# A change to a kernel

A Trainium2 kernel in raw Bass. Each change is traced through the code before it is run; then its result is given, and at the end why.

## The inputs

The reference program's inputs, by name, type and shape:

~~~text
L0_attn_x: float32 [2, 1024, 128]
L0_attn_miu_x: float32 [1, 1, 128]
L0_attn_lambda_: float32 [5, 1, 1, 128]
L0_attn_A_lora: float32 [128, 160]
L0_attn_B_lora: float32 [5, 32, 128]
L0_attn_td_miu: float32 [1, 1, 128]
L0_attn_td_A: float32 [128, 64]
L0_attn_td_B: float32 [64, 128]
L0_attn_u: float32 [2, 64]
L0_attn_Wr: float32 [128, 128]
L0_attn_Wk: float32 [128, 128]
L0_attn_Wv: float32 [128, 128]
L0_attn_Wg: float32 [128, 128]
L0_attn_Wo: float32 [128, 128]
L0_attn_gn_gamma: float32 [128]
L0_attn_gn_beta: float32 [128]
L0_ffn_router_w: float32 [128, 16]
L0_ffn_w1: float32 [16, 128, 256]
L0_ffn_b1: float32 [16, 256]
L0_ffn_w2: float32 [16, 256, 128]
L0_ffn_b2: float32 [16, 128]
L0_c: float32 [2, 128]
L0_wmod: float32 [128, 768]
L1_attn_Wq: float32 [128, 512]
L1_attn_Wk: float32 [128, 512]
L1_attn_Wv: float32 [128, 512]
L1_attn_Wo: float32 [512, 128]
L1_ffn_gate_w: float32 [8, 128]
L1_ffn_w1: float32 [8, 128, 704]
L1_ffn_w2: float32 [8, 704, 128]
L1_ffn_w3: float32 [8, 128, 704]
L1_c: float32 [2, 128]
L1_wmod: float32 [128, 768]
~~~

## The kernel

This version passes the check below. Parts that the changes do not touch are left out, as marked.

~~~python
from contextlib import ExitStack
import numpy as np
import concourse.bass as bass
from concourse import mybir
F32 = mybir.dt.float32
I32 = mybir.dt.int32
U32 = mybir.dt.uint32
ALU = mybir.AluOpType
ACT = mybir.ActivationFunctionType
AX = mybir.AxisListType
P = 128
BATCH, SEQ, C = 2, 1024, 128
CHUNKS = SEQ // P
# ... lines 14 to 51 left out
def shape_constants():
# ... lines 53 to 55 left out
    parts["ident"] = (row == col)
# ... lines 57 to 82 left out
CONST_AT, _ = shape_constants()
CONST_COLS = max(b for _, b in CONST_AT.values())
def bass_adaln_stack(nc, t, out):
    ctx = ExitStack()
    with ctx:
# ... lines 88 to 91 left out
        const = sb("const", [P, CONST_COLS])
        def cst(name):
            a, b = CONST_AT[name]
            return const[:, a:b]
# ... lines 96 to 102 left out
        bank = [quad[:, i, :] for i in range(4)]
        bank.append(None)
        pair = ctx.enter_context(nc.psum_tensor("pair", [P, 1024], F32))
        bank[4] = ctx.enter_context(nc.psum_tensor("bank6", [P, 512], F32))
# ... lines 107 to 109 left out
        s_w1 = sem("s_w1")
# ... lines 111 to 135 left out
        W0T = {n: sb(n, shape) for n, (shape, _) in rwkv_parameters(t).items()}
        halves = [pair[:, 0:512], pair[:, 512:1024]]
        wall = sb("wall", [P, E0, W0])
        with nc.cleanup_on_exit():
            rwkv_phase(nc, t, const, x_sb, x_bc, eps_pow, mod_col, mod_row, bank, pair, cst, W0T, mv0, rstd0, W1, s_w1,
                       s_w2, sbw, h_all, blank, s_fill, router, s_router, gate, s_gate,
                       wall, s_wall, mx0, oh0, idf0, ends0, slot0, s_sent0)
        with nc.sbuf_tensor("hT_all", [P, TILES, P], F32) as hT_all:
            with nc.cleanup_on_exit():
                expert_phase(nc, t, const, bank + halves, cst, wall, s_wall, h_all, ends0, s_sent0, mx0,
                             gate, gate_rows, s_gate, yt, weight, slot0, s_back)
                layer1_phase(nc, t, const, x_sb, x_bc, eps_pow, sbw[:, 1], mod_col, mod_row, quad, bank, pair, cst,
                             hT_all, W1, s_w1, s_w2, s_fill, gate_rows, yt, weight, slot0, s_back, wall, h_all,
# ... lines 149 to 166 left out
def rwkv_phase(nc, t, const, x_sb, x_bc, eps_pow, mod_col, mod_row, bank, pair, cst, W0T, mv, rstd, W1, s_w1, s_w2,
               sbw_all, h_all, blank, s_fill, router, s_router, gate, s_gate1, wall, s_wall, mx, oh, idf, ends,
               slot, s_sent):
    with ExitStack() as ctx:
# ... lines 171 to 189 left out
        FIRST, NEXT, REST = (0, 1), (1, 4), (4, CHUNKS)
# ... lines 191 to 195 left out
        N = BATCH * P
# ... lines 197 to 254 left out
        s_ktT = sem("s_ktT")
        s_ktm = sem("s_ktm")
        s_kv = sem("s_kv")
        s_cross = sem("s_cross")
# ... lines 259 to 306 left out
        def _(sp):
# ... lines 308 to 310 left out
            sp.dma_start(const[:, 0:2 * P], t["const"][:, 0:2 * P]).then_inc(s_ident, 16)
# ... lines 312 to 316 left out
            sp.dma_start(const[:, 2 * P:], t["const"][:, 2 * P:]).then_inc(s_const, 16)
# ... lines 318 to 322 left out
            for n in "qkv":
                sp.dma_start(W1[n][:, :], t["L1_attn_W" + n]).then_inc(s_w1, 16)
            turned_wo = t["L1_attn_Wo"].rearrange("(j p) n -> p j n", p=P)
            sp.dma_start(W1["o"][HL_DIM:P, :, :], turned_wo[0:P - HL_DIM]).then_inc(s_w1, 16)
            sp.dma_start(W1["o"][0:HL_DIM, :, :], turned_wo[P - HL_DIM:P]).then_inc(s_w1, 16)
# ... lines 328 to 360 left out
        def _(dve):
# ... lines 362 to 430 left out
            def front():
# ... lines 432 to 449 left out
                dve.memset(bank[5][:, N:2 * N], 0.0).then_inc(s_cross, 1)
# ... lines 451 to 506 left out
            def one_hot(k):
                tiles, at, count = span(k)
# ... lines 509 to 511 left out
                dve.tensor_tensor(oh[:, at, :], cst("iota16")[:, None, :].to_broadcast([P, count, E0]),
                                  idf[:, at, None].to_broadcast([P, count, E0]), ALU.is_equal).then_inc(s_roh, 1)
            def place_of(k):
                tiles, at, count = span(k)
                full_k, over_k = (cst("full16"), cst("to_over16")) if k == 0 else (full_at, to_over)
                ranked = bank[3 if k == 0 else 1][:, 0:(count + 1) * E0].rearrange("p (c e) -> p c e", e=E0)
                here = slice(0, count + 1)
                dve.wait_ge(s_rank, k + 1)
                dve.wait_ge(s_next, 4 * k)
                dve.scalar_tensor_tensor(out=new_i[:, :], in0=ranked[:, count, :], scalar=float(P), in1=full_k[:, :],
                                         op0=ALU.add, op1=ALU.subtract).then_inc(s_place, 1)
                dve.tensor_tensor(beyond[:, here, :], ranked, full_k[:, None, :].to_broadcast([P, count + 1, E0]),
# ... lines 524 to 535 left out
                dve.tensor_tensor(shift[:, here, :], beyond[:, here, :],
                                  delta[:, None, :].to_broadcast([P, count + 1, E0]), ALU.mult).then_inc(s_place, 1)
# ... lines 538 to 540 left out
                dve.tensor_tensor(places[:, at, :], target[:, 0:count, :], oh[:, at, :], ALU.mult).then_inc(s_place, 1)
                dve.wait_ge(s_place, k * 10 + 9)
                dve.tensor_reduce(slotf[:, at], places[:, at, :], AX.X, ALU.add).then_inc(s_place, 1)
            def next_of(k):
                tiles, at, count = span(k)
                full_k = cst("full16") if k == 0 else full_at
                dve.scalar_tensor_tensor(out=grown[:, :], in0=new[:, k, 1:], scalar=float(P), in1=shift[:, count, :],
# ... lines 548 to 635 left out
        def _(pool):
# ... lines 637 to 645 left out
            def deviations(c0, c1):
                pool.wait_ge(s_var, BATCH * c1)
                count = 2 * ((FIRST, NEXT, REST).index((c0, c1)))
                pool.tensor_scalar(rstd_bc[:, :, c0:c1], mv_bc[:, :, c0:c1, 1], LN_EPS, None, ALU.add).then_inc(s_rstd, 1)
                pool.wait_ge(s_rstd, count + 1)
# ... lines 651 to 752 left out
        def _(act):
# ... lines 754 to 830 left out
                    if m:
                        act.wait_ge(s_r, i * LEVELS + m)
                        act.wait_ge(s_k, i * LEVELS + m)
                        act.wait_ge(s_rc, i * 2 * LEVELS + 2 * m)
                    act.activation(halves(rl[m + 1], m)[:, :, 0], halves(rl[m], m)[:, :, 0],
                                   ACT.Copy).then_inc(s_rc, 1)
                    act.activation(halves(kl[m + 1], m)[:, :, 1], halves(kl[m], m)[:, :, 1],
                                   ACT.Copy).then_inc(s_rc, 1)
                    if prepare and m == 0:
                        modulate(i + 1)
                    if i >= 2 and m == 0:
                        take_h(i - 2)
                    if tail and m == 1:
                        scale_heads(i - 1, 1 - q)
                    if i >= 2 and m == 2:
                        take_logits(i - 2)
                    if prepare and m == 3:
                        lora_tanh(i + 1)
                    if m == 4:
                        doubled(i, q, rls, rd, 1)
                    if m == 5:
                        doubled(i, q, kls, kd, 0)
                if prepare:
                    act.wait_ge(s_ktT, i + 1)
                    act.activation(ktm[:, :, :], bank[4][:, 0:N].rearrange("p (b n) -> p b n", b=BATCH),
                                   ACT.Copy).then_inc(s_ktm, 1)
                    decay_tanh(i + 1)
                    take_k_v(i + 1, 1 - q)
                scores = pair[:, :].rearrange("p (u n) -> p u n", u=4)
                act.wait_ge(s_leaf, i * 5 + 5)
                act.activation(att[0:64, :, 64:128], scores[0:64, :, 160:224], ACT.Copy).then_inc(s_off, 1)
                act.activation(att[0:32, :, 32:64], scores[0:32, :, 224:256], ACT.Copy).then_inc(s_off, 1)
                act.activation(att[64:96, :, 96:128], scores[64:96, :, 224:256], ACT.Copy).then_inc(s_off, 1)
                if prepare:
                    take_decay_r_g(i + 1, 1 - q)
                if i + 2 < CHUNKS:
                    norm(i + 2)
            def take_last_but_one(n, q):
                take_h(n - 1)
            def take_last(n, q):
                take_h(n)
            steps(act, front, step, (take_last_but_one, scale_heads, take_last))
        @block.tensor
        def _(pe):
            def columns(layer):
                pe.wait_ge(s_wmod[layer], 16)
                for n in range(2):
                    at = layer * 4 + n * 2
                    last = pe.matmul(bank[3][:, at:at + 2], wmod[:, layer, n * C:(n + 1) * C], silu_c[:, layer, :],
                                     start=True, stop=True)
                last.then_inc(s_cols, 1)
            def rows(layer, parts, out):
                for k, part in enumerate(parts):
                    for b in range(BATCH):
                        at = (k * 2 + b) * C
                        last = pe.matmul(out[:, at:at + C], silu_c[:, layer, b:b + 1].to_broadcast([P, P]),
                                         wmod[:, layer, part * C:(part + 1) * C], start=True, stop=True)
                last.then_inc(s_rows, 1)
            def transpose_x(n):
                pe.wait_ge(s_xn, n * BATCH + BATCH)
                for b in range(BATCH):
                    last = pe.transpose(bank[1][:, b * P:(b + 1) * P], xn[:, b, :], cst("ident"))
                last.then_inc(s_xt, 1)
            def lora(n):
                pe.wait_ge(s_xm, n + 1)
                pe.matmul(bank[1][:, 0:N], a_lora[:, 0:P], xm[:, :, :].rearrange(flat), start=True, stop=True)
                pe.matmul(bank[1][3 * LORA:4 * LORA, N:2 * N], a_lora[:, P:P + LORA], xm[:, :, :].rearrange(flat),
                          start=True, stop=True, tile_position=(0, 3 * LORA)).then_inc(s_lora, 1)
            def mix(n):
                pe.wait_ge(s_lh, n * 2 + 2)
                if not isinstance(n, int) or n:
                    pe.wait_ge(s_gate, n)
                for f in range(4):
                    rows = slice(f * LORA, (f + 1) * LORA)
                    pe.matmul(mixed(f), b_pad[rows, f, :], lh[rows, :], start=True, stop=True,
                              tile_position=(f * LORA, 0))
                rows = slice(3 * LORA, 4 * LORA)
                pe.matmul(mixed(4), b_last[rows, :], lh4[rows, :], start=True, stop=True,
                          tile_position=(3 * LORA, 0)).then_inc(s_mix, 1)
            def project(n):
# ... lines 911 to 916 stand in the diff
                    last = pe.matmul(bank[2][:, N + b * P:N + (b + 1) * P], xx[:, 2, b, :], wT[:, 1, :], start=True,
                                     stop=True)
                last.then_inc(s_proj, 1)
                pe.wait_ge(s_tw, n + 1)
                pe.matmul(bank[1][:, N:2 * N], td_b[:, :], tw[:, :], start=True, stop=True).then_inc(s_td, 1)
                pe.wait_ge(s_xx, n * MIXES + 4)
                pe.matmul(bank[3][:, 0:N], wT[:, 2, :], xx[:, 3].rearrange(flat), start=True,
                          stop=True).then_inc(s_proj, 1)
                pe.wait_ge(s_xx, n * MIXES + 5)
                pe.matmul(bank[0][:, N:2 * N], wT[:, 3, :], xx[:, 4].rearrange(flat), start=True,
                          stop=True).then_inc(s_proj, 1)
            def front():
                pe.wait_ge(s_silu, 3)
                pe.wait_ge(s_ident, 16)
                columns(0)
                keep_busy(2)
                transpose_x(0)
                rows(0, (2, 5), pair[:, 0:512])
                rows(0, (3, 4), bank[4])
                pe.wait_ge(s_w0["lora"], 16 * 2)
                lora(0)
                columns(1)
                pe.wait_ge(s_w0["mix"], 16 * 3)
                pe.wait_ge(s_colv, 4)
                mix(0)
                rows(1, (2, 5), pair[:, 512:1024])
                rows(1, (3, 4), bank[5])
                pe.wait_ge(s_w0["project"], 16 * 4)
                project(0)
                pe.wait_ge(s_clamp, 8)
                pe.wait_ge(s_sbw, 4)
            def leaf_scores(slot, k_op, r_op):
                for u in range(4):
                    h, b = u // 2, u % 2
                    rows = slice(h * RW_DIM, (h + 1) * RW_DIM)
                    for k in range(4):
                        cols = slice(b * P + k * LEAF, b * P + (k + 1) * LEAF)
                        pe.matmul(pair[k * LEAF:(k + 1) * LEAF, u * 256 + slot * LEAF:u * 256 + (slot + 1) * LEAF],
                                  k_op[rows, cols], r_op[rows, cols], start=True, stop=True,
                                  tile_position=(h * RW_DIM, k * LEAF))
            def transpose_heads(n, q):
                pe.wait_ge(s_yn, n * 4 + 4)
                for b in range(BATCH):
                    last = pe.transpose(bank[4][:, N + b * P:N + (b + 1) * P], yn[:, b, :], cst("ident"))
                last.then_inc(s_zt, 1)
# ... lines 962 to 967 stand in the diff
                    last = pe.matmul(bank[4][:, b * P:(b + 1) * P], zT[:, b, :], wT[:, 4, :], start=True, stop=True)
                last.then_inc(s_o, 1)
            def transpose_h(n):
                pe.wait_ge(s_nmod, n * 4 + 4)
                for b in range(BATCH):
                    last = pe.transpose(bank[2][:, b * P:(b + 1) * P], h_bc[:, b, n, :], cst("ident"))
                last.then_inc(s_rxt, 1)
            def logits(n):
                pe.wait_ge(s_router, 16)
                pe.wait_ge(s_rht, n + 1)
                for b in range(BATCH):
                    last = pe.matmul(bank[2][:, 256 + b * E0:256 + (b + 1) * E0], hTr[:, b, :], router[:, :], start=True,
                                     stop=True)
                last.then_inc(s_rlog, 1)
            def blocks(k):
                a, b = BATCHES[k]
                return bank[3 if k == 0 else 1], a * BATCH, (b - a) * BATCH, (b - a) * BATCH + 1
            def first_rows(k):
                out, first, count, wide = blocks(k)
                if k == 0:
                    pe.wait_ge(s_const, 16)
                    rows = cst("first16")
                else:
                    pe.wait_ge(s_place, k * 10 - 2)
                    rows = target[:, blocks(k - 1)[2], :]
                pe.matmul(out[:, 0:wide * E0], cst("ident"), rows[:, None, :].to_broadcast([P, wide, E0]), start=True,
                          stop=False, skip_group_check=True)
            def ranks(k):
                out, first, count, wide = blocks(k)
                pe.wait_ge(s_roh, k + 1)
                pe.matmul(out[:, 0:count * E0], cst("before"), oh[:, first:first + count, :].rearrange("p c e -> p (c e)"),
                          start=False, stop=True, skip_group_check=True)
                for n in range(count):
                    last = pe.matmul(out[:, (n + 1) * E0:wide * E0], cst("ones"),
                                     oh[:, first + n:first + n + 1, :].to_broadcast([P, wide - 1 - n, E0]), start=False,
                                     stop=True, skip_group_check=True)
                last.then_inc(s_rank, 1)
            def step(i, q, prepare, tail):
                rl, kl, v_sb = rls[q], kls[q], vs[q]
                keep_busy(5 if tail else 2)
                start(pe, i)
                if prepare:
                    transpose_x(i + 1)
                if i >= 2:
                    transpose_h(i - 2)
                if tail:
                    keep_busy(2)
                for m in (1, 2, 3, 4):
                    pe.wait_ge(s_r, i * LEVELS + m)
                    pe.wait_ge(s_k, i * LEVELS + m)
                    pe.wait_ge(s_rc, i * 2 * LEVELS + 2 * m)
                    pe.nop(nofuse=True)
                    leaf_scores(m, kl[m], rl[m])
                    if i >= 2 and m == 1:
                        logits(i - 2)
                    if tail and m == 1:
                        keep_busy(2)
                        transpose_heads(i - 1, 1 - q)
                    if prepare and m == 2:
                        lora(i + 1)
                    elif m == 2:
                        keep_busy(3, 3)
                    if i == CHUNKS - 2 and m == 2:
                        first_rows(0)
# ... lines 1032 to 1043 stand in the diff
                pe.wait_ge(s_r, i * LEVELS + 6)
                pe.wait_ge(s_k, i * LEVELS + 6)
                pe.wait_ge(s_rc, i * 2 * LEVELS + 12)
                pe.nop(nofuse=True)
                for b in range(BATCH):
                    for k in (0, 2):
                        s0 = b * P + k * LEAF
                        for h in range(RW_HEADS):
                            rows, at = slice(h * RW_DIM, (h + 1) * RW_DIM), (h * BATCH + b) * 256
                            pe.matmul(pair[k * LEAF:(k + 1) * LEAF, at + 224:at + 256],
                                      kl[5][rows, s0:s0 + LEAF], rl[5][rows, s0 + LEAF:s0 + 2 * LEAF], start=True,
                                      stop=True, tile_position=(h * RW_DIM, k * LEAF))
                for b in range(BATCH):
                    for h in range(RW_HEADS):
                        rows, at = slice(h * RW_DIM, (h + 1) * RW_DIM), (h * BATCH + b) * 256
                        last = pe.matmul(pair[0:64, at + 160:at + 224], kl[6][rows, b * P:b * P + 64],
                                         rl[6][rows, b * P + 64:b * P + 128], start=True, stop=True,
                                         tile_position=(h * RW_DIM, 0))
                last.then_inc(s_leafmm, 1)
                pe.wait_ge(s_k, i * LEVELS + 7)
                pe.wait_ge(s_r, i * LEVELS + 7)
                pe.wait_ge(s_rc, i * 2 * LEVELS + 14)
                if tail:
                    pe.wait_ge(s_gated, i)
                if prepare:
                    for b in range(BATCH):
                        last = pe.transpose(bank[4][:, b * P:(b + 1) * P], kl[7][:, b * P:(b + 1) * P], cst("ident"))
                    last.then_inc(s_ktT, 1)
                    project(i + 1)
                else:
# ... lines 1074 to 1079 stand in the diff
                    pe.matmul(bank[5][:, b * P:(b + 1) * P], rl[7][:, b * P:(b + 1) * P], state[:, b, :],
                              start=True, stop=False, skip_group_check=True)
                    for h in range(RW_HEADS):
                        last = pe.matmul(bank[5][:, b * P + h * RW_DIM:b * P + (h + 1) * RW_DIM],
                                         att[:, h * BATCH + b, :], v_sb[:, b, h * RW_DIM:(h + 1) * RW_DIM], start=False,
                                         stop=True, skip_group_check=True)
                if not prepare:
                    last.then_inc(s_kv, 1)
                    return
                pe.wait_ge(s_ktm, i + 1)
                if i == 0:
                    pe.wait_ge(s_cross, 1)
                for b in range(BATCH):
                    for h in range(RW_HEADS):
                        cols = slice(h * RW_DIM, (h + 1) * RW_DIM)
                        last = pe.matmul(bank[5][cols, N + b * P + h * RW_DIM:N + b * P + (h + 1) * RW_DIM],
                                         ktm[:, b, cols], v_sb[:, b, cols], start=True, stop=True,
# ... lines 1097 to 1102 stand in the diff
                logits(n - 1)
                keep_busy(2, 3)
                ranks(2)
                transpose_heads(n, q)
                keep_busy(4, 3)
                output(n, q)
                keep_busy(3, 3)
                first_rows(3)
                keep_busy(5, 3)
                transpose_h(n)
                logits(n)
                ranks(3)
            steps(pe, front, step, (drain,))
def gather_results(pool, t, yt, slot, c, s_back):
    for b in range(BATCH):
        n = b * CHUNKS + c
        pool.indirect_dma_start(out=yt[:, n, :], out_offset=None, in_=t["moe0_slots"],
                                in_offset=bass.IndirectOffsetOnAxis(ap=slot[:, n:n + 1], axis=0)).then_inc(s_back[c], 16)
def expert_phase(nc, t, const, bank, cst, wall, s_wall, h_all, ends, s_sent, mx, gate,
                 gate_rows, s_gate, yt, weight, slot, s_back):
    with ExitStack() as ctx:
        def sb(name, shape, dt=F32):
            return ctx.enter_context(nc.sbuf_tensor(name, shape, dt))
        def sem(name):
            return nc.alloc_semaphore(name)
        ALL = E0 + EXTRA0
        DEPTH = len(bank)
        LOADS = ((0, 2), (2, 4), (4, 8), (8, 12), (12, 16))
        OVER = ((0, 2), (2, 6), (6, 11), (11, EXTRA0))
        STORES = ((0, 4), (4, 8), (8, 12), (12, 16), (16, 20), (20, 24), (24, 28), (28, ALL))
        le = sb("r_le", [1, EXTRA0, len(BATCHES), E0])
        te = sb("r_te", [1, EXTRA0])
        expert = sb("expert_of_tile", [1, EXTRA0], I32)
        wdyn = sb("e_w", [P, EXTRA0, W0])
        xg = sb("e_xg", [P, ALL, C])
        xgT = [sb(f"e_xgT{k}", [P, P]) for k in range(DEPTH)]
        hid = [sb(f"e_hid{k}", [P, 2, P]) for k in range(DEPTH)]
        yg = sb("e_yg", [P, ALL, C])
        s_step, s_tile, s_exp = sem("r_s_step"), sem("r_s_tile"), sem("r_s_exp")
        s_x = [sem(f"e_s_x{g}") for g in range(len(LOADS) + len(OVER))]
        s_wt = [sem(f"e_s_wt{d}") for d in range(EXTRA0)]
        s_out = sem("e_s_out")
        e_xt, e_xc, e_up, e_gelu, e_down, e_y = (sem("e_s_xt"), sem("e_s_xc"), sem("e_s_up"), sem("e_s_gelu"),
                                                 sem("e_s_down"), sem("e_s_y"))
        s_grow, s_growc = sem("e_s_grow"), sem("e_s_growc")
        block = ctx.enter_context(nc.Block())
        def tr(k):
            return bank[k][:, 2 * P:3 * P]
        def down(k):
            return bank[k][:, 3 * P:4 * P]
        def weights(n):
            return wall[:, n, :] if n < E0 else wdyn[:, n - E0, :]
        @block.sync
        def _(sp):
            rows = t["moe0_slots"][0:USED_ROWS, :].rearrange("(e p) n -> p e n", p=P)
            def load_weights(d):
                e = sp.value_load(expert[0:1, d:d + 1], min_val=0, max_val=E0 - 1)
                sp.dma_start(wdyn[:, d, :], t["experts0"][bass.ds(e, 1), :, :].rearrange("e p n -> p (e n)"))\
                    .then_inc(s_wt[d], 16)
            def store(a, b):
                sp.wait_ge(e_y, b)
                sp.dma_start(rows[:, a:b, :], yg[:, a:b, :]).then_inc(s_out, 16)
            sp.wait_ge(s_sent, 16 * TILES)
            for g, (a, b) in enumerate(LOADS):
                sp.dma_start(xg[:, a:b, :], rows[:, a:b, :]).then_inc(s_x[g], 16)
            for g, (a, b) in enumerate(OVER):
                sp.dma_start(xg[:, E0 + a:E0 + b, :], rows[:, E0 + a:E0 + b, :]).then_inc(s_x[len(LOADS) + g], 16)
            sp.wait_ge(s_tile, 1)
            for d in range(EXTRA0):
                load_weights(d)
            for a, b in STORES:
                store(a, b)
        @block.gpsimd
        def _(pool):
            pool.wait_ge(s_out, 16 * len(STORES))
            gather_results(pool, t, yt, slot, 0, s_back)
        @block.scalar
        def _(act):
            act.wait_ge(s_grow, 1)
            act.activation(gate_rows[:, :, :], bank[6][:, 0:E1_LIVE * C].rearrange("p (e n) -> p e n", e=E1_LIVE),
# ... lines 1183 to 1190 left out
        def _(dve):
# ... lines 1192 to 1217 left out
        def _(pe):
            pe.wait_ge(s_gate, 16)
            for e in range(E1_LIVE):
                last = pe.matmul(bank[6][:, e * C:(e + 1) * C], gate[:, e:e + 1].to_broadcast([P, P]), cst("ident"),
                                 start=True, stop=True)
            last.then_inc(s_grow, 1)
            for _ in range(3):
                pe.matmul(bank[5][:, 0:2 * P], cst("ident"), const[:, 0:2 * P], start=True, stop=True)
            def transpose(n):
                if n < E0:
                    pe.wait_ge(s_x[[b > n for _, b in LOADS].index(True)], 16)
                else:
                    pe.wait_ge(s_x[len(LOADS) + [b > n - E0 for _, b in OVER].index(True)], 16)
# ... lines 1231 to 1234 left out
                pe.transpose(tr(n % DEPTH), xg[:, n, :], cst("ident")).then_inc(e_xt, 1)
# ... lines 1236 to 1245 left out
            def down_product(n):
# ... lines 1247 to 1250 left out
                pe.matmul(down(n % DEPTH), weights(n)[:, W0 - 1:W0].to_broadcast([P, P]), cst("ident"), start=False,
# ... lines 1252 to 1260 left out
            for _ in range(14):
                pe.matmul(bank[0][:, 0:2 * P], cst("ident"), const[:, 0:2 * P], start=True, stop=True)
def layer1_phase(nc, t, const, x_sb, x_bc, eps_pow, sbw, mod_col, mod_row, quad, bank, pair, cst, hT_all, W, s_w1, s_w2,
                 s_fill, gate_rows, yt, weight, slot0, s_back, wall, h_all, out):
    with ExitStack() as ctx:
# ... lines 1266 to 1347 left out
        p_xn, p_turn, p_hT = sem("p_s_xn"), sem("p_s_turn"), sem("p_s_hT")
# ... lines 1349 to 1354 left out
                                                      sem("r1_eg"), sem("r1_cw"))
        r_pay, r_sent = sem("r1_pay"), [sem(f"r1_sent{q}") for q in range(2)]
        s_cnt, s_tab, s_table = sem("g_s_cnt"), sem("g_s_tab"), sem("g_s_table")
        NT, NB = ALL1, 3
        F = range(FULL1 + 1)
        wall_cols = wall[:, :, :].rearrange("p e n -> p (e n)")
        wt = [wall_cols[:, k * EXPERT1:(k + 1) * EXPERT1] for k in range(NB)]
        xg = [sb(f"f_xg{k}", [P, 2, PAY]) for k in range(NB)]
        xT = [sb(f"f_xT{k}", [P, T1]) for k in range(2)]
        xT_last = sb("f_xT_last", [P, T1])
        sa = [sb(f"f_sa{k}", [P, T1]) for k in range(3)]
        hid = [sb(f"f_hid{k}", [P, FULL1 + 1, T1]) for k in range(2)]
        token_of = [sb(f"f_token{k}", [P, 2], U32) for k in range(2)]
        yg = [sb(f"f_y{k}", [P, 2, C]) for k in range(2)]
        y_last = sb("f_y_last", [P, BATCH, C])
        cw = sb("f_cw", [P, BATCH, E])
        back = [yt[:, 0:ROUTED1 * 2, :].rearrange("p (c k) n -> p c k n", k=2), h_all[:, 0:ROUTED1 * 2, :].rearrange("p (c k) n -> p c k n", k=2)]
        warm = sb("f_warm", [P, 1])
        turned = pair[:, 0:T1]
        acc = [bank[4][:, 0:P], bank[5][:, 0:P]]
        f_x = [sem(f"f_s_x{k}") for k in range(NB)]
        f_w = [sem(f"f_s_w{k}") for k in range(NB)]
        f_turn, f_xT, f_up, f_sa, f_hid = sem("f_s_turn"), sem("f_s_xT"), sem("f_s_up"), sem("f_s_sa"), sem("f_s_hid")
        f_down, f_y, f_tok, f_cw = sem("f_s_down"), sem("f_s_y"), sem("f_s_tok"), sem("f_s_cw")
        f_sent = [sem(f"f_s_sent{k}") for k in range(2)]
        f_back = [sem(f"f_s_back{b}") for b in range(BATCH)]
        f_sum, f_last, f_out, f_blank = sem("f_s_sum"), sem("f_s_last"), sem("f_s_out"), sem("f_s_blank")
        block = ctx.enter_context(nc.Block())
        def unit(i, k, d):
            return i + (k + d) // PER, (k + d) % PER
        def live(i, k, d, last=UNITS):
            return not isinstance(i, int) or 0 <= i * PER + k + d < last
        def upto(n, most):
            return min(n, most) if isinstance(n, int) else n
        def filled(i, k):
            return upto(i * PER + k + 2, UNITS + 3)
        def steps(eng, step):
            step(0, -2)
            step(0, -1)
            for i in range(2):
                for k in range(PER):
                    step(i, k)
            for n in range(0, CHUNKS - 3):
                for k in range(PER):
                    step(n + 2, k)
            for k in range(PER + 3):
                step(CHUNKS - 1, k)
        USUAL = {"stats": 3, "normalise": 4, "logits": 5, "top2": 6, "rank": 7, "slots": PER}
        def routed(i, k, part):
            for m in (i - 2, i - 1, i):
                if 0 <= m < ROUTED1 and (i - 1 - m) * PER + k == USUAL[part]:
                    return m
            return None
        def head(h):
            return slice(h * D, (h + 1) * D)
        def beside(h):
            return (h + 1) % HPG
        def block_of(n, f):
            return n * len(F) + f
        def halves(n):
            return 1 if EARLY1 <= n < EARLY1 + 2 * NARROW1 and (n - EARLY1) % 2 else 2
        def before(n):
            return sum(halves(m) for m in range(n))
        def sent(q, n):
            return 16 * sum(halves(m) for m in range(n) if m % 2 == q)
        def entry(n):
            m = n - EARLY1
            return WIDE1 + m // 2 if halves(n) == 1 else m // 2 if m < 2 * NARROW1 else m - NARROW1
        def up_bank(n, f):
            return quad[:, block_of(n, f) % 4, :]
        def x_of(n):
            return xT[n % 2] if n < TILES1 else xT_last
        def entering(c, b):
            return bank[b][:, 0:P] if c == 0 else proj[:, 3 * P:4 * P]
        def enters(i, k):
            return (i + 1, k - 4) if k in (4, 5) and 0 <= i < CHUNKS - 1 else None
        COUNT = (CHUNKS - 1, PER + 1)
        LATE = 3
        @block.tensor
        def _(pe):
# ... lines 1435 to 1446 stand in the diff
            pe.sem_inc(s_mask, 1)
# ... lines 1448 to 1453 stand in the diff
                b, j = q // GROUPS, q % GROUPS
                cols = slice(j * P, (j + 1) * P)
                hT = hT_all[:, b * CHUNKS + m, :]
                if j == 0:
                    pe.wait_ge(p_hT, m * BATCH + (b + 1))
                pe.wait_ge(s_qkv, (now + 3) * 2)
                if 0 <= i < CHUNKS - 1 and k in (5, 6):
                    pe.wait_ge(p_hT, (i + 1) * BATCH + k - 4)
                if enters(i, k):
                    enter(*enters(i, k))
                pe.matmul(proj[:, 0:P], W["q"][:, cols], hT, start=True, stop=True)
                pe.matmul(proj[:, P:2 * P], W["k"][:, cols], hT, start=True, stop=True)
                pe.matmul(proj[:, 2 * P:3 * P], hT, W["v"][:, cols], start=True,
                          stop=True).then_inc(s_proj, 1)
            def token_major(i, k):
                now = i * PER + k
                pe.wait_ge(s_kqt, upto((now + 2) * 2, UNITS * 2 + 2))
                pe.wait_ge(s_ng, upto(now + 2, UNITS + 3))
                if k % GROUPS == 3 and live(i, k, -4):
                    pe.wait_ge(s_outc, i * BATCH + (k - 3) // GROUPS)
                last = None
                if live(i, k, 1):
                    q = unit(i, k, 1)[1]
                    pe.wait_ge(s_qkv, (now + 3) * 2)
                    pe.transpose(token[:, 0:P], qk[q][:, 1, :], cst("ident"))
                    last = pe.transpose(token[:, P:2 * P], qk[q][:, 0, :], cst("ident"))
                if live(i, k, -1):
                    q = unit(i, k, -1)[1]
                    pe.wait_ge(s_gc, now + 1)
                    last = pe.transpose(token[:, 2 * P:3 * P], gT[q][:, :], cst("ident"))
                if k % GROUPS == 2 and live(i, k, -3):
                    q = unit(i, k, -3)[1]
                    pe.wait_ge(s_oc, now + 1)
                    for j in J:
                        last = pe.matmul(token[:, 3 * P:4 * P], oT[q - GROUPS + 1 + j][:, :], W["o"][:, j, :],
                                         start=(j == 0), stop=(j == GROUPS - 1))
                if last is not None:
                    last.then_inc(s_tok, 1)
            def products(i, k):
                now = i * PER + k
                pe.wait_ge(s_mask, now + 2)
                last = None
                if live(i, k, 1):
                    q = unit(i, k, 1)[1]
                    for a in range(2):
                        for h in H:
                            last = pe.matmul(quad[:, h, a * P:(a + 1) * P], qk[q][head(h), 1 - a, :],
                                             qk[q][head(h), a, :], start=True, stop=True, tile_position=(h * D, 0))
                if live(i, k, -1):
                    q = unit(i, k, -1)[1]
                    pe.wait_ge(s_ac, now + 1)
                    for h in H:
                        last = pe.matmul(quad[:, h, 2 * P:3 * P], qk[q][head(h), 0, :], aT[q][head(h), :], start=True,
                                         stop=True, tile_position=(h * D, 0))
                if last is not None:
                    last.then_inc(s_row, 1)
            def from_states(i, k):
                now = i * PER + k
                pe.wait_ge(s_gc, upto(now + 1, UNITS + 1))
                pe.wait_ge(s_ac, upto(now + 1, UNITS + 1))
                pe.wait_ge(s_oc, now + 1)
                pe.wait_ge(s_st, upto(now + 6, UNITS))
                m = routed(i, k, "slots")
                if m is not None:
                    pe.wait_ge(r_place, m * 2 + 1)
                pe.nop(nofuse=True)
                q = unit(i, k, -2)[1]
                for part in range(2):
                    if live(i, k, 0):
                        for h in H:
                            pe.matmul(left[head(h), part * P:(part + 1) * P],
                                      states[k][head(h), (0 if part else 2 * D):(D if part else 3 * D)],
                                      qk[k][head(h), 1 - part, :], start=(part == 0), stop=False,
                                      tile_position=(h * D, h * D), skip_group_check=True)
                    if live(i, k, -2):
                        for h in H:
                            pe.matmul(right[head(beside(h)), 0:P],
                                      states[q][head(h), (2 - part) * D:(3 - part) * D],
                                      qk[q][head(h), 0, :] if part else aT[q][head(h), :], start=(part == 0),
                                      stop=False, tile_position=(h * D, beside(h) * D), skip_group_check=True)
# ... lines 1534 to 1599 left out
            def turn(n):
# ... lines 1601 to 1605 left out
                for k in range(halves(n)):
                    rows = xg[n % NB][:, k, 0:C] if n < TILES1 else pays[(CHUNKS - 1) % 2][:, k, 0, 0:C]
                    last = pe.transpose(turned[:, k * P:(k + 1) * P], rows, cst("ident"))
# ... lines 1609 to 1655 left out
        def _(act):
            act.sem_inc(s_x, BATCH)
            def enter(c, b):
                act.wait_ge(p_turn, c * BATCH + b + 1)
                act.activation(hT_all[:, b * CHUNKS + c, :], entering(c, b), ACT.Identity, bias=mod_col[:, 1, 0, b:b + 1],
                               scale=mod_col[:, 1, 1, b:b + 1]).then_inc(p_hT, 1)
            for b in range(BATCH):
                enter(0, b)
            def step(i, k):
# ... lines 1665 to 1674 left out
                if live(i, k, 2):
# ... lines 1676 to 1681 left out
                    if enters(i, k):
                        enter(*enters(i, k))
# ... lines 1684 to 1736 left out
        def _(dve):
# ... lines 1738 to 1794 left out
            def top2(m, count=True):
# ... lines 1796 to 1811 left out
                if not count:
# ... lines 1813 to 2040 left out
        def _(pool):
# ... lines 2042 to 2171 left out
        def _(sp):
# ... lines 2173 to 2221 left out
def kernel(**inputs):
# ... lines 2223 to 2231 left out
    host = {
        "const": shape_constants()[1],
# ... lines 2234 to 2269 left out
~~~

## The check

Each version is built for the chip and then run in the instruction-level simulator with its race detector on. The run must end, and the outputs must be finite and agree with the reference within bounds. A version can fail by a data race, a semaphore race, a deadlock, NaN or inf, wrong values, a read of memory that it has not written, or a refusal by the build. The simulator fills memory that was never written with NaN and refuses most reads of bytes that still belong to an earlier tile.

## Change 1, to the kernel above

~~~diff
--- before.py
+++ after.py
@@ -911,6 +911,8 @@
                 pe.wait_ge(s_xx, n * MIXES + 1)
                 pe.matmul(bank[1][0:TD_RANK, 0:N], td_a[:, :], xx[:, 0].rearrange(flat), start=True,
                           stop=True).then_inc(s_td, 1)
+                if n:
+                    keep_on(1)
                 pe.wait_ge(s_xx, n * MIXES + 3)
                 pe.matmul(bank[2][:, 0:N], wT[:, 0, :], xx[:, 1].rearrange(flat), start=True, stop=True)
                 for b in range(BATCH):
@@ -962,6 +964,9 @@
             def keep_busy(count, of=4):
                 for _ in range(count):
                     pe.matmul(bank[of][:, 0:N], cst("ident"), const[:, 0:N], start=True, stop=True)
+            def keep_on(count):
+                for _ in range(count):
+                    pe.matmul(bank[5][:, 0:N], cst("ident"), const[:, 0:N], start=True, stop=True)
             def output(n, q):
                 pe.wait_ge(s_zg, n + 1)
                 for b in range(BATCH):
@@ -1032,12 +1037,19 @@
                         ranks(0)
                     if tail and m == 3:
                         output(i - 1, 1 - q)
+                if i == CHUNKS - 2:
+                    keep_on(2)
                 if i >= 2:
                     pe.wait_ge(s_rlg, i - 1)
                 if i == CHUNKS - 2:
                     pe.wait_ge(s_place, 8)
                 if prepare:
                     mix(i + 1)
+                    if i == 0:
+                        pe.wait_ge(s_cross, 1)
+                    keep_on(1)
+                else:
+                    keep_on(2)
                 pe.wait_ge(s_diag, i * 4 + 4)
                 pe.nop(nofuse=True)
                 leaf_scores(0, kd, rd)
@@ -1074,6 +1086,8 @@
                     first_rows(1)
                     ranks(1)
                     keep_busy(2, 3)
+                if i == CHUNKS - 3:
+                    keep_on(3)
                 pe.wait_ge(s_att, i * 4 + 4)
                 pe.wait_ge(s_off, i * 3 + 3)
                 for b in range(BATCH):
@@ -1097,6 +1111,7 @@
                                          tile_position=(0, h * RW_DIM), skip_group_check=True)
                 last.then_inc(s_kv, 1)
             def drain(n, q):
+                keep_busy(4, 3)
                 transpose_h(n - 1)
                 keep_busy(3, 3)
                 first_rows(2)
@@ -1435,12 +1450,9 @@
             def enter(c, b):
                 pe.wait_ge(p_xn, c * BATCH + b + 1)
                 pe.transpose(entering(c, b), pxn[:, b, :], cst("ident")).then_inc(p_turn, 1)
-            for _ in range(5):
-                pe.matmul(bank[2][:, 0:2 * P], cst("ident"), const[:, 0:2 * P], start=True, stop=True)
-            for b in range(BATCH):
-                enter(0, b)
-            pe.wait_ge(p_hT, BATCH)
-            pe.wait_ge(s_w1, 16 * 5)
+            def keep_on(n):
+                for _ in range(n):
+                    pe.matmul(bank[2][:, 0:2 * P], cst("ident"), const[:, 0:2 * P], start=True, stop=True)
             pe.sem_inc(s_qkv, 2)
             pe.sem_inc(s_kqt, 2)
             pe.sem_inc(s_ng, 3)
@@ -1448,6 +1460,12 @@
             pe.sem_inc(s_gc, 1)
             pe.sem_inc(s_oc, 3)
             pe.sem_inc(s_ac, 1)
+            pe.wait_ge(s_w1, 16 * 5)
+            keep_on(8)
+            for b in range(BATCH):
+                enter(0, b)
+            keep_on(2)
+            pe.wait_ge(p_hT, BATCH)
             def project(i, k):
                 now = i * PER + k
                 m, q = unit(i, k, 2)
~~~

### Trace

1. The hunks in order.
 - `project(n)`: for nonzero n, one `keep_on(1)` between the first `s_td` matmul and the `s_xx` wait for 3.
 - New `keep_on` in the first phase: PE matmul into `bank[5][:, 0:N]`, reads `const[:, 0:N]`.
 - `step`: `keep_on(2)` at i = 6 before the `s_rlg` wait. After `mix`, `keep_on(1)` with an `s_cross` wait at i = 0. `keep_on(2)` when not preparing.
 - `step`: `keep_on(3)` at i = 5 before the `s_att` wait.
 - `drain`: `keep_busy(4, 3)` into `bank[3][:, 0:N]`.
 - `layer1_phase`: five warm matmuls and the two `enter` calls leave the start. The `s_w1` wait, `keep_on(8)`, the `enter` calls, `keep_on(2)` and the `p_hT` wait now follow the `sem_inc` group.

2. Operands. N = 2 * 128 = 256, so `const[:, 0:N]` is the part that the first load, `const[:, 0:2 * P]`, fills with `s_ident` += 16. PE waits `s_ident` for 16 in `front`. The moving operand is [128, 256] and the output is 256 fp32 columns, 1 KiB, inside one 2 KiB bank. `cst("ident")` is already an operand of `keep_busy`. No tensor or semaphore is added. The name `keep_on` in `project` resolves at call time, after the `def` has run, since `front` and `step` are called from `steps` at the end. The operands are legal.

3. What else lives in bank 5? `rows(1, (3, 4), bank[5])` fills 4 * 128 = 512 columns in `front`. DVE then executes `dve.memset(bank[5][:, N:2 * N], 0.0).then_inc(s_cross, 1)`. Later columns 0:256 take the per-chunk output product and columns 256:512 the `ktm` product. The first new write is in step 0 after `mix(1)`. Could it meet DVE's memset in the same bank? The added `pe.wait_ge(s_cross, 1)` precedes it. `project(0)` has no new matmul because n is 0, and `project(1)` comes after the wait. `front` also waits `s_sbw` for 4 at its end; the lines that read the rows out are left out.

4. Does the new `start=True` damage data in the other half? The Trainium skill's PSUM page says that such a matmul clears the written bits of the whole bank on the quadrants it writes, but not data. The zeros in the off-diagonal part of columns 256:512 therefore stay as data. The `ktm` products use `start=True, stop=True` and overwrite their own diagonal columns, so cleared bits do not matter to them.

5. Is an accumulation split? The output group for each b opens with `start=True, stop=False` and is closed by the `att` products. At i = 5, `keep_on(3)` stands before the `s_att` and `s_off` waits, hence before the group opens. No `keep_on` lies between the opening matmul and the last `att` product. The next chunk's groups open again with `start=True`, so the trash in columns 0:256 is overwritten before anyone is signalled through `s_kv`.

6. Is the previous chunk's output still wanted when `keep_on` overwrites it? Step 1: with `tail`, `transpose_heads(0, ...)` runs at m = 1 and waits `s_yn` for 0 * 4 + 4 = 4. That covers the four normalised pieces of chunk 0. The new matmul comes after the m loop. Step 3: `s_yn` for 2 * 4 + 4 = 12. Step 6: `transpose_heads(5)` waits for 24, before `keep_on(2)`. Step 7: 28, before the non-preparing `keep_on(2)`. The normalised values come from the output product, so its columns have been read by then. The lines defining `tail` are left out; `i - 1` as its argument fits i >= 1, and step 0 has no earlier output.

7. The other half raises a bank question: could an engine still be reading columns 256:512 of the previous chunk, for the state update, when PE writes 0:256? Both cover all quadrants, so an unordered pair would be a bank conflict. Step i passes `s_r` and `s_k` for i * 7-or-more levels (the printed waits reach `i * LEVELS + 7`), `s_rc`, `s_lh` through `mix`, and `s_yn` before the new write. The output and state products share the one `s_kv` increment, so their readers are released together. Whether the state read precedes one of these increments on its engine lies in DVE lines left out. Nothing printed shows it late; it remains the largest uncertainty.

8. The `project(i + 1)` call at i = 1 runs later still, after `s_gated` for 1, `s_k` and `s_r` at level 7. Anything that orders the `mix` site also orders this one. At i = 5 the `keep_on(3)` site is later again.

9. `drain`: `keep_busy(4, 3)` writes bank 3 columns 0:256. The place tables of batch 0 were there, and their reader is `place_of(0)`. At i = 6 PE waits `s_place` for 8 before `mix(7)` overwrites the bank, and step 7 already issues `keep_busy(3, 3)` and `keep_busy(2, 3)`. `blocks(k)` puts batches 1 to 3 in bank 1. Is the product `bank[3][:, 0:N]` of `project(7)` still needed? It is input to chunk 7, whose products PE has completed by the drain, and step 7's `keep_busy(3, 3)` at m = 2 comes earlier. It closes there.

10. `layer1_phase`. The moved increments only come sooner. `s_qkv`, `s_gc`, `s_oc` and `s_ac` pace PE: their further increments follow PE products such as `s_proj`, which cannot start until `project` runs after the `p_hT` wait. The totals 2, 2, 3, 1, 3, 1 are unchanged. Could the moved `s_w1` wait hang? Its loads are three for q, k, v and two for `Wo`, 5 * 16 = 80 = `16 * 5`, issued by SP in the first phase and dependent on nothing here.

11. Could the reordered `enter` form a cycle? PE waits `p_xn` for 1 and 2, transposes into banks 0 and 1, and increments `p_turn`. ACT waits `p_turn` 1 and 2 and increments `p_hT` to 2. PE then waits `p_hT` for `BATCH` = 2. The two `keep_on(2)` matmuls between use bank 2, not the banks ACT reads. `quad` bank 2 is first wanted by `products`, after the `p_hT` wait, and is written there with `start=True`. Other engines' use of bank 2 in the prologue is in lines left out; none is printed.

12. Forecast: no certain fault was found. The riskiest new access is `keep_on(1)` after `mix` in bank 5. The `s_cross` wait closes it at step 0 and `s_yn` closes the output columns later; the state half rests on unprinted DVE order. A bank conflict there is the likeliest failure, and a pass is more likely.

Verdict before the run: it passes the check (chance of passing: 75 in 100).

### Result

The version passed the check. It also gave the right result on a Trainium2 chip.

## Why change 1 passed

A near version failed with a data race:

~~~text
PsumBankConflict: PSUM bank conflict (core 0): Activation READ(bank6) and the earlier PE WRITE(bank6) both use PSUM bank 6, partitions 0-31, and nothing orders them: the earlier instruction is PE instruction #146 and engine Activation is only synchronized with PE instructions through #144.
Prior Instruction I-2423 :  PE Matmult out=[dt.float32@bank6_set+256:[[512, 128], [1, 256]]] in=[dt.float32@const_set:[[1292, 128], [1, 256]], dt.float32@const_set:[[1292, 128], [1, 128]]] start_tensor_calc=True stop_tensor_calc=True tile_size=(128, 128) tile_position=(0, 0) 
[cut]
~~~

From that version to this one:

~~~diff
--- before.py
+++ after.py
@@ -967,5 +967,5 @@
             def keep_on(count):
                 for _ in range(count):
-                    pe.matmul(bank[4][:, N:2 * N], cst("ident"), const[:, 0:N], start=True, stop=True)
+                    pe.matmul(bank[5][:, 0:N], cst("ident"), const[:, 0:N], start=True, stop=True)
             def output(n, q):
                 pe.wait_ge(s_zg, n + 1)
@@ -1046,4 +1046,6 @@
                 if prepare:
                     mix(i + 1)
+                    if i == 0:
+                        pe.wait_ge(s_cross, 1)
                     keep_on(1)
                 else:
~~~

The new dummy matmul writes `bank[5][:, 0:N]`. The places most easily broken are the other users of that bank. DVE executes `dve.memset(bank[5][:, N:2 * N], 0.0).then_inc(s_cross, 1)`, and at `i == 0` the added `pe.wait_ge(s_cross, 1)` stands before the first `keep_on(1)`. Later `pe.wait_ge(s_yn, n * 4 + 4)` in `transpose_heads` precedes the new writes in a step with `tail`, so the old output columns should already be read. The DVE readers of the state columns are not printed.

The near version wrote `bank[4][:, N:2 * N]` in the same `keep_on`. The message names `bank6_set+256` with 256 columns, which is that operand, because `bank[4]` is the tensor `bank6`. Activation was ordered only through PE instruction #144, while the write was #146. The Activation instruction is not named; likely it is a read released by an earlier PE increment, which the trailing dummy matmul does not join. Moving the target to `bank[5]` takes the write off that bank, and the `s_cross` wait guards the new one. No run without that wait, but on bank 5, is shown, so the two runs test the choice of bank and not the wait.

The deciding rule, in the message and the Trainium skill's PSUM page, is that two engines need an order per bank and quadrant, whatever the columns.

The trace in hindsight. The forecast was right. It rests on step 3 for the memset, with step 6 for the output half. Step 7 is false where it counts "the printed waits reach `i * LEVELS + 7`" among what step i passes before the new write. Before `keep_on(1)` after `mix`, the printed `s_r` and `s_k` waits reach `i * LEVELS + 4`; the waits for 6 and 7 come afterwards. Step 7 also rested on left-out DVE lines. Step 10's list of totals leaves out `pe.sem_inc(s_mask, 1)`, which stands in the same group and is also unchanged. Step 9 took "`mix(7)` overwrites the bank" from the unprinted `mixed`, and step 10's pacing of PE by later increments and step 11's prologue users of bank 2 rest partly on left-out lines. The run settles, for the simulator, the doubts of steps 7 and 11; the chip run gave the right result.

To carry over. When a dummy matmul is added to keep PE busy, list every engine that reads or writes its PSUM bank in any column, and find what orders each access: for one before the dummy, usually a wait already passed on PE; for one after it, usually that engine's wait for an increment of the dummy or of a later matmul; at the first trip as well as later ones.
